# A change to a kernel

A Trainium2 kernel in raw Bass. Each change is traced through the code before it is run; then its result is given, and at the end why.

## The inputs

From the reference program:

~~~python
kernel_name = 'mk_early_fusion_embed_d1_tok_img256_r4_2f1540'
~~~

The reference program's inputs, by name, type and shape:

~~~text
x: float32 [16, 64, 56, 56]
x_txt: int32 [16, 77]
pos_S: int32 [77]
L0_tok_W1: float32 [576, 64]
L0_tok_b1: float32 [64]
L0_tok_W2: float32 [64, 576]
L0_tok_b2: float32 [576]
L0_tok_W3: float32 [576, 64]
L0_tok_b3: float32 [64]
L0_txt_emb_table: float32 [16, 64]
L0_txt_input_weight: float32 [1]
L0_txt_position_weight: float32 [1]
L0_txt_ln1_w: float32 [6, 64]
L0_txt_ln1_b: float32 [6, 64]
L0_txt_ln2_w: float32 [6, 64]
L0_txt_ln2_b: float32 [6, 64]
L0_txt_w1: float32 [6, 64, 256]
L0_txt_b1: float32 [6, 256]
L0_txt_w2: float32 [6, 256, 64]
L0_txt_b2: float32 [6, 64]
L0_txt_lnf_w: float32 [64]
L0_txt_lnf_b: float32 [64]
L0_attn_t: float32 [4]
L0_attn_w_qkv: float32 [64, 384]
L0_attn_mem_kv: float32 [2, 4, 32, 4]
L0_attn_w_out: float32 [128, 64]
L0_attn_b_out: float32 [64]
L0_attn_g_out: float32 [64]
L0_attn_g_pre: float32 [64]
L0_ffn_gate_w: float32 [64, 8]
L0_ffn_gate_b: float32 [8]
L0_ffn_w1: float32 [8, 64, 256]
L0_ffn_b1: float32 [8, 256]
L0_ffn_w2: float32 [8, 256, 64]
L0_ffn_b2: float32 [8, 64]
~~~

## The kernel

This version passes the check below. Parts that the changes do not touch are left out, as marked.

~~~python
from contextlib import ExitStack
import concourse.bass as bass
from concourse import mybir
F32 = mybir.dt.float32
I32 = mybir.dt.int32
ALU = mybir.AluOpType
ACT = mybir.ActivationFunctionType
AX = mybir.AxisListType.X
P = 128
C = 64
NB = 16
HW = 56
# ... lines 13 to 29 left out
LN_EPS = 1e-5
PER_LAYER = NB + 2
CH = 27
CP = N // CH
# ... lines 34 to 37 left out
E = 8
CAP = -(-(5 * TOK) // (4 * E))
ST = 504
SP_ = 126
TILES_E = -(-CAP // ST)
STRIDE = TILES_E * ST
# ... lines 44 to 47 left out
WPK = FF + 2 * C + 3
# ... lines 49 to 58 left out
def early_fusion(nc, x_pad, x_txt, pos_ids, tw1, tb1, tw2, tb2, tw3, tb3, emb, iw, pw, ln1w, ln1b, ln2w, ln2b,
# ... lines 60 to 63 left out
    experts_d = nc.dram_tensor("experts_scratch", (E, P, WPK), F32, kind="Internal").ap()
    used_d = nc.dram_tensor("used_scratch", (CP, 1), I32, kind="Internal").ap()
# ... lines 66 to 69 left out
    with ExitStack() as ctx:
        def sb(name, shape, dt=F32):
            return ctx.enter_context(nc.sbuf_tensor(name, shape, dt))
# ... lines 73 to 148 left out
        toki = sb("toki", [16, NB * SEQ], I32)
        tokf = sb("tokf", [16, NB * SEQ])
        vocab = sb("vocab", [P, 8])
        posi = sb("posi", [P, SEQ], I32)
# ... lines 153 to 160 left out
        X = [sb(f"X{i}", [CP, CH, C]) for i in range(2)]
# ... lines 162 to 167 left out
        SQ3 = sb("SQ3", [CP, CH, C])
        ROW = [sb(f"ROW{i}", [CP, CH, RW]) for i in range(2)]
# ... lines 170 to 173 left out
        nt = sb("nt", [CP, 2 * CH])
        ms = sb("ms", [CP, CH])
        vv = sb("vv", [CP, 2 * CH])
        rr = sb("rr", [CP, 2 * CH])
        vv2 = sb("vv2", [CP, CH])
        rr2 = sb("rr2", [CP, CH])
        vv3 = sb("vv3", [CP, CH])
        rr3 = sb("rr3", [CP, CH])
# ... lines 182 to 207 left out
        SLOT = [sb(f"SLOT{i}", [CP, CH], I32) for i in range(2)]
# ... lines 209 to 217 left out
        IDX = [sb(f"IDX{i}", [SP_, 4], I32) for i in range(4)]
        WE = [sb(f"WE{i}", [P, WPK]) for i in range(4)]
        YTS = sb("YTS", [P, PAIR])
        STARTS = sb("STARTS", [CP, E, TILES_E])
        NUMBER = sb("NUMBER", [CP, E * TILES_E])
        PLACE = sb("PLACE", [CP, 8])
        USED = sb("USED", [CP, E * TILES_E])
        COUNT = sb("COUNT", [CP, E * TILES_E])
        FREE_ = sb("FREE_", [CP, E * TILES_E])
        PICK = sb("PICK", [CP, E * TILES_E])
        TILE = sb("TILE", [CP, 1])
        TILEI = sb("TILEI", [CP, 1], I32)
        names = """consts zeroed dinit
            pa_in0 pa_in1 conv_done relu_done gate_mm tanh_done prod_done mix_mm mix_out mt_done mt_tr st0 st1 h_text
            ln_xc ln_sq ln_var ln_pow ln_out lnd v9_done t_done kx_done xt_done sc_done soft_sub exp_done
            ptr_done pt_done pv_done ao_done aod softd ffw x2_tr x2_cp f1_mm gelu_done f2_mm f2_add
            emb_oh emb_mm embd wts xb_done passed_pe passed_dve passed_pool
            x_in0 x_in1 f_xc f_sq f_var f_pow f_xs f_xn f_xr fd f_tr f_trc f_km f_kmx f_nk f_nkr f_wrow f_em f_emt f_emc f_fx f_fy g_mm g_cp wqd q_g p_lx
# ... lines 236 to 242 stand in the diff
        stored = [z["st0"], z["st1"]]
        x_in = [z["x_in0"], z["x_in1"]]
        scat = [z["s_sc0"], z["s_sc1"]]
        e_in = [z[f"e_in{i}"] for i in range(4)]
        e_sc = [z[f"e_s{i}"] for i in range(4)]
        consts = [(ident[:], ident_d), (w1c[:], tw1), (w2c[:], tw2), (w3c[:], tw3), (b1c[:], tb1), (b2c[:], tb2), (b3c[:], tb3),
                  (bias_t[:], bias_d), (hmask[0:C, :], hmask_d[:, 0:HEADS // 2]), (hmask[C:P, :], hmask_d[:, HEADS // 2:HEADS]), (vocab[:], vocab_d), (toki[:], x_txt), (posi[:], pos_ids),
                  (tabs[:], table_d), (embs[:], emb), (iws[:, 0:1], iw), (iws[:, 1:2], pw), (gpre_s[:], gpre),
                  (WQ[:], wqkv), (memk_s[:], memk), (VM[:], memv), (wout_s[:, 0:C], wout), (bout_s[0:CP, 0:C], bout), (bout_s[CP:P, 0:C], bout[0:P - CP, :]),
                  (gateb[:], gateb_d), (centre[:], centre_d), (boutT_s[:, 0:CP], boutT), (boutT_s[:, CP:P], boutT[:, 0:P - CP]), (goutc_s[:], goutc),
                  (gout_s[:, 0:C], gout), (gate_s[:], gate), (BD[:], bd_d), (TRI[:], tri_d), (KEEP[:], keep_d), (DESC[:], desc_d),
                  (TKN[:], tokn_d), (PLACE[:], vocab_d[0:CP, :]), (lnw[:, 2, :], ln1w[0]), (lnw[:, 3, :], ln1b[0])]
        ALL_CONSTS = 16 * len(consts)
# ... lines 256 to 258 left out
        class Chain:
            def __init__(self, eng, s, base):
                self.eng, self.s, self.base, self.n = eng, s, base, 0
            def after(self, ins, own=False):
                self.n += 1
                ins.then_inc(self.s, 1)
                self.eng.wait_ge(self.s, self.base + self.n)
                if own:
                    self.eng.sem_inc(z["passed_dve"], 1)
# ... lines 268 to 280 left out
        def text_at(l, d, t):
            return l * NB + GB * d + t
        def gate_place(c):
            return 1 + 2 * (c // 2 % 2), HALF * (c % 2)
        LN_STEPS, AO_STEPS, SOFT_STEPS = 5, 2, 2
        def tile_place(l, n):
            return (n, l) if n < NB else (4 + 2 * l + n - NB, GROUPS - 1)
        TA, TB, T2, CTX = 4, 5, 6, 7
        NG = -(-CH // 4)
        XO = HID + 8
        TURNS = -(-NP // 4)
        def chunks(g):
            return range(4 * g, min(4 * g + 4, CH))
        def round_of(r):
# ... lines 295 to 300 stand in the diff
            return [(b - 1, 1 - par, NG + g - n)] if post1 else []
        def all_batches(eng, batch, halves=False):
            def kw(h):
                return dict(h=h) if halves else {}
            batch(-1, 1, grp=False, post1=False, post2=False, **kw(-1))
            batch(0, 0, post1=False, post2=False, **kw(0))
            batch(1, 1, post2=False, **kw(0))
            for k in range(NB // 2 - 2):
                for par in range(2):
                    batch(2 * k + 2 + par, par, **kw(k + 1))
            batch(NB - 2, 0, **kw(NB // 2 - 1))
            batch(NB - 1, 1, pre=False, **kw(NB // 2 - 1))
            batch(NB, 0, grp=False, pre=False, **kw(NB // 2))
            batch(NB + 1, 1, grp=False, pre=False, post1=False, **kw(NB // 2))
# ... lines 315 to 324 left out
        def exists(t, n):
            return not isinstance(t, int) or t >= n
        @block.sync
        def _(sp):
            for dst, src in consts:
                sp.dma_start(dst, src).then_inc(z["consts"], 16)
            def load_tile(par, b, g):
                for half in range(2):
                    rows = slice(C * half, C * half + C)
                    sp.dma_start(PA[par][rows, :], x_pad[b, :, bass.ds(g * (ROWS * PW) + half, 10 * PW)]
                                 ).then_inc(pa_in[par], 16)
                    sp.dma_start(PB[par][rows, :], x_pad[b, :, bass.ds(g * (ROWS * PW) + 2 + half * PW, 8 * PW)]
                                 ).then_inc(pa_in[par], 16)
            def store_tile(i, par, b, g):
                sp.wait_ge(z["mix_out"], i + 1)
                sp.dma_start(h_f[bass.ds(b * (N * C) + g * (TT * C), TT * C)].rearrange("(a p f) -> p a f", a=2, p=TP),
# ... lines 341 to 344 left out
            sp.dma_start(experts_d[:, :, 0:FF], ew1).then_inc(z["wpk"], 16)
            sp.dma_start(experts_d[:, :, W2_AT:B1_AT], ew2.rearrange("e p f c -> e p (f c)")).then_inc(z["wpk"], 16)
            sp.dma_start(experts_d[:, :, B1_AT:B2_AT], eb1).then_inc(z["wpk"], 16)
            for half in range(2):
                sp.dma_start(experts_d[:, C * half:C * half + C, B2_AT:WPK], eb2, allow_slow_non_contiguous=True).then_inc(z["wpk"], 16)
            sp.wait_ge(z["zeroed"], 1)
            def clear_slots(k):
                sp.dma_start(slots_f[bass.ds(k * (P * 357), P * 357)].rearrange("(p f) -> p f", p=P),
# ... lines 353 to 385 left out
            def load_x(b, par):
                sp.dma_start(X[par][:, :, :].rearrange("p j c -> p (j c)"),
                             h_f[bass.ds(b * (N * C), N * C)].rearrange("(p f) -> p f", p=CP)).then_inc(x_in[par], 16)
            def store_h(b, par):
                sp.wait_ge(z["p_h2"], b + 1)
                sp.dma_start(out_f[bass.ds(b * (N * C), N * C)].rearrange("(p j c) -> p j c", p=CP, j=CH),
                             ROW[par][:, :, 0:C]).then_inc(z["o_st"], 16)
            load_x(0, 0)
            load_x(1, 1)
            sp.wait_ge(z["f_xr"], 1)
            load_x(2, 0)
            for k in range(NB // 2 - 2):
                for d in range(1, 3):
                    sp.wait_ge(z["f_xr"], 2 * k + d + 1)
                    load_x(2 * k + d + 2, d % 2)
                    store_h(2 * k + d - 1, 1 - d % 2)
            sp.wait_ge(z["f_xr"], NB - 2)
# ... lines 403 to 425 stand in the diff
            for t in range(WHOLE, LIVE):
                load_r(t, t % 4)
            for q in range(4):
                sp.wait_ge(e_sc[q], 64 * ((LIVE + 3 - q) // 4) + 16)
            sp.wait_ge(z["o_st"], 16 * NB + 16)
        @block.tensor
        def _(pe):
            def wait_first(s, value):
                pe.wait_ge(s, value)
                if not isinstance(value, int):
                    pe.sem_inc(z["passed_pe"], 1)
            def mm(o, w, r, start=True, stop=True):
                return nc.tensor.matmul(o, w, r, start=start, stop=stop)
# ... lines 439 to 535 left out
            def step(l, d, g, chain=True):
                k = l * 2 + d - 1
                for t in range(HALF_STEPS):
                    i, _, _ = tile_at(l, d, t)
                    _, par, rounds = tile_at(l, d, t + 1)
# ... lines 541 to 630 left out
            def key_shift(par, n):
                mm(PS[0:CP, 2, 0:HID * n].rearrange("p (n c) -> p n c", n=n), parts(ONER[:, :]),
                   parts(NKR[par][:, :]).unsqueeze(1).to_broadcast([P, n, HID]), stop=False)
# ... lines 634 to 696 left out
            def batch(b, par, grp=True, pre=True, post1=True, post2=True):
                for g in range(NG):
                    if post1 and g == 0:
# ... lines 700 to 703 left out
                    if post1 and g == 0:
                        pe.wait_ge(z["p_ctc"], b)
                        mm(PS[:, TA, 0:CX], CT[:, :], wout_s[:, :]).then_inc(z["p_m"], 1)
                    if post2 and g == 3:
# ... lines 708 to 715 left out
                    if post1 and 1 <= g < 3:
                        outputs(b, par, 2 * g - 2)
                    if pre and 4 <= g < 6:
                        if g == 4 and post2:
                            pe.wait_ge(z["p_slot"], b - 1)
                        if g == 4 and post1:
# ... lines 722 to 734 left out
                    for bq, pq, gq in lagged(b, par, g, 1, grp, post1):
# ... lines 736 to 739 left out
                    if post1 and 1 <= g < 3:
# ... lines 741 to 749 left out
            def slot(t, q, live=True):
                up = live or t == LIVE
                w = WE[(q + 3) % 4]
                if exists(t, 1) and up:
                    pe.wait_ge(e_in[(q + 3) % 4], rounds_of(t - 1, (q + 3) % 4) if q else rounds_of(t - 1, 3))
                    pe.wait_ge(z["e_xc"], t)
# ... lines 756 to 760 left out
                    last.then_inc(z["e_hm"], 1)
                if exists(t, 2):
                    if exists(t, 3):
                        pe.wait_ge(z["e_yb"], t - 2)
                    wait_first(z["e_yc"], t - 1)
                    for p in range(2):
                        last = nc.tensor.transpose(PS[0:SP_, 7, P * p:P * p + P], YTS[:, SP_ * p:SP_ * p + SP_], ident[:, :])
                    last.then_inc(z["e_y"], 1)
                if live:
                    wait_first(z["e_x"], t + 1)
# ... lines 771 to 774 left out
                    last.then_inc(z["e_xt"], 1)
                if exists(t, 1) and up:
                    for f in range(2):
                        wait_first(z["e_h"], 2 * t - 1 + f)
# ... lines 779 to 781 left out
                    last.then_inc(z["e_ym"], 1)
            pe.wait_ge(z["u_count"], 1)
            mm(PS[0:CP, T2, 0:E], ONES[0:CP, :], CR[:, :]).then_inc(z["u_mm"], 1)
            all_tiles(pe, slot)
        @block.scalar
        def _(act):
# ... lines 788 to 820 left out
            def step(l, d, g, chain=True):
                k = l * 2 + d - 1
                b0 = GB * (1 - g)
                for t in range(HALF_STEPS):
                    i, _, _ = tile_at(l, d, t)
# ... lines 826 to 864 left out
                act.wait_ge(z["f_tr"], TURNS * b + n + 1)
                o = KW * n
                w = min(KW, NP * CP - o)
                fn(XNT[par][:, o:o + w], PS[:, T2, 0:w], ACT.Copy).then_inc(z["f_trc"], 1)
            def copy_q(b, par, g):
                act.wait_ge(z["q_tr"], NG * b + g + 1)
                w = CP * len(chunks(g))
                fn(QT[par][:, 4 * CP * g:4 * CP * g + w], PS[:, T2, 0:w], ACT.Copy).then_inc(z["q_trc"], 1)
            def take_y(b, r):
                n = len(round_of(r))
                act.wait_ge(z["p_y"], 4 * (b - 1) + r + 1)
                y = PS[0:CP, TA, 0:CX * n].rearrange("p (j c) -> p j c", c=CX)
                fn(Y[:, YP * r:YP * r + n, :], y, ACT.Copy)
                fn(SQ2[:, YP * r:YP * r + n, :], y[:, :, 0:C], ACT.Square).then_inc(z["p_yb"], 1)
# ... lines 879 to 885 stand in the diff
                    last = fn(XR[par][:, j, :], X[par][:, j, :], ACT.Identity, bias=XS_[par][:, 1, j:j + 1],
                              scale=XS_[par][:, 0, j:j + 1])
                if j1 == CH:
                    last.then_inc(z["f_xr"], 1)
            def take_kv(b, par, g):
                G = NG * b + g
                u = (par + g) % 2
                n = len(chunks(g))
                act.wait_ge(z["q_mm"], G + 1)
                if not first(G, 2):
                    act.wait_ge(z["q_ctx"], G - 1)
                fn(V[u][:, 0:n, 0:HID], PS[0:CP, 3, 0:HID * n].rearrange("p (n c) -> p n c", n=n), ACT.Copy
                   ).then_inc(z["q_v"], 1)
                fn(EK[u][:, 0:n, :], PS[0:CP, 2, 0:HID * n].rearrange("p (n c) -> p n c", n=n), ACT.Exp
                   ).then_inc(z["q_ek"], 1)
            def batch(b, par, grp=True, pre=True, post1=True, post2=True):
                for g in range(NG):
                    if grp and g == 0:
                        take_kv(b, par, 0)
                        act.wait_ge(z["f_emt"], b + 1)
                        fn(EMT[par][:, :], PS[0:MEM, TB, 0:P], ACT.Copy).then_inc(z["f_emc"], 1)
                    if post1 and 2 <= g < 4:
# ... lines 908 to 914 stand in the diff
                        fn(SQ[:, :, :], XC[:, :, :], ACT.Square).then_inc(z["f_sq"], 1)
                    if post2 and g == 3:
                        act.wait_ge(z["p_d"], b - 1)
                        fn(EX[:, :, :], D[:, :, :], ACT.Exp).then_inc(z["p_ex"], 1)
                    if grp and 2 <= g < 6:
                        if g == 2:
                            act.wait_ge(z["f_xs"], b + 1)
                        if g == 2 and post2:
                            act.wait_ge(z["p_h2"], b - 1)
# ... lines 924 to 930 stand in the diff
                        take_y(b, 2 * g - 2)
                    if grp and g + 1 < NG:
                        take_kv(b, par, g + 1)
                    if grp:
                        G = NG * b + g
                        u = (par + g) % 2
                        n = len(chunks(g))
                        act.wait_ge(z["q_sub"], G + 1)
                        fn(QE[u][:, 0:n, :], QS[u][:, 0:n, :], ACT.Exp).then_inc(z["q_exp"], 1)
# ... lines 940 to 948 stand in the diff
                act.wait_ge(e_in[q], rounds_of(t, q))
                for k4 in range(4):
                    last = fn(RX[q % 2][:, k4, :], R[q][:, k4, 0:C], ACT.Identity, bias=R[q][:, k4, C:C + 1],
                              scale=R[q][:, k4, C + 1:C + 2])
                last.then_inc(z["e_x"], 1)
            def slot(t, q, live=True):
                if exists(t, 2):
                    act.wait_ge(z["e_ym"], t - 1)
                    if exists(t, 3):
                        act.wait_ge(z["e_y"], t - 2)
                    fn(YTS[:, :], PS[:, 6, 0:PAIR], ACT.Identity, bias=WE[(q + 2) % 4][:, FF + 2 * C + 2:WPK]
                       ).then_inc(z["e_yc"], 1)
                if exists(t, 1) and (live or t == LIVE):
                    act.wait_ge(z["e_hm"], t)
                    for f in range(2):
                        bank = 2 + 2 * (1 - q % 2)
                        fn(HE[1 - q % 2][:, f, :, :], PS[:, bank:bank + 2, 256 * f:256 * f + PAIR], ACT.Relu,
                           bias=WE[(q + 3) % 4][:, FF + 2 * C + f:FF + 2 * C + f + 1]).then_inc(z["e_h"], 1)
                if live:
                    act.wait_ge(z["e_xt"], t + 1)
                    fn(XE[q % 2][:, :], PS[:, q % 2, 0:PAIR], ACT.Copy).then_inc(z["e_xc"], 1)
                    if not isinstance(t, int) or t + 1 < LIVE:
# ... lines 971 to 974 left out
        def _(pool):
# ... lines 976 to 978 left out
            for n in range(TILES_E):
# ... lines 980 to 993 left out
                    pool.wait_ge(z["pv_done"], j + 1)
                    gp.tensor_copy(XB[q][:, :, :], XNt[:, b:b + 1, :].to_broadcast([SEQ, 2, C]))
                    gp.tensor_copy(V9[q][:, :, 0:HD], XNt[:, b, :].rearrange("p (h d) -> p h d", h=HEADS)
                                   ).then_inc(z["v9_done"], 1)
                if chain:
                    ln_power(k * 2 + 2, b0, b0 + GB)
            half_layers(pool, step)
            ln_power(4 * LAYERS - 1, GB, NB)
            ln_power(4 * LAYERS, GB, NB)
            def scatter(b, par, js):
                for j in js:
                    gp.indirect_dma_start(out=slots_d[:, :],
                                          out_offset=bass.IndirectOffsetOnAxis(ap=SLOT[par][:, j:j + 1], axis=0),
# ... lines 1007 to 1019 stand in the diff
                    scatter(b - 2, par, range(MOST, CH))
            MOST = 17
            pool.wait_ge(z["wts"], 16 * CLEARS)
            all_batches(pool, batch)
            pool.wait_ge(z["o_st"], 16 * NB + 16)
            def scatter_out(t, q):
                pool.wait_ge(z["e_o"], t + 1)
                if not isinstance(t, int):
                    pool.sem_inc(z["passed_pool"], 1)
                for k4 in range(4):
                    gp.indirect_dma_start(out=out_rows,
                                          out_offset=bass.IndirectOffsetOnAxis(ap=IDX[q][:, k4:k4 + 1], axis=0),
                                          in_=OE[q][:, k4, :], in_offset=None, bounds_check=TOK - 1,
                                          oob_is_err=False).then_inc(e_sc[q], 16)
# ... lines 1034 to 1039 left out
        def _(dve):
            ve = nc.vector
            def bc(ap, shape):
                return ap.to_broadcast(shape)
            LNX = [SEQ, NB, C]
            def ln_centre(n, b0, b1):
                ch = Chain(dve, z["lnd"], n * LN_STEPS)
                ch.after(ve.reduce_sum(st1[:, b0:b1], XS[:, b0:b1, :], AX))
                ch.after(ve.tensor_scalar(st1[:, b0:b1], st1[:, b0:b1], -1.0 / C, None, ALU.mult))
                ve.tensor_tensor(TC_[:, b0:b1, :], XS[:, b0:b1, :], bc(st1[:, b0:b1].unsqueeze(2), [SEQ, b1 - b0, C]),
                                 ALU.add).then_inc(z["ln_xc"], 1)
            def ln_variance(n, b0, b1):
                ch = Chain(dve, z["lnd"], n * LN_STEPS + 2)
                dve.wait_ge(z["ln_sq"], n + 1)
                ch.after(ve.reduce_sum(st2[:, b0:b1], TSQ[:, b0:b1, :], AX))
                ve.tensor_scalar(st2[:, b0:b1], st2[:, b0:b1], 1.0 / C, LN_EPS, ALU.mult, ALU.add
                                 ).then_inc(z["ln_var"], 1)
            def ln_scale(n, w, b0, b1):
                ch = Chain(dve, z["lnd"], n * LN_STEPS + 3)
                shape = [SEQ, b1 - b0, C]
                tc = TC_[:, b0:b1, :]
                dve.wait_ge(z["ln_pow"], n + 1)
                ch.after(ve.tensor_tensor(tc, tc, bc(strs[:, b0:b1].unsqueeze(2), shape), ALU.mult))
                ch.after(ve.tensor_tensor(tc, tc, bc(lnw[:, w:w + 1, :], shape), ALU.mult))
                ve.tensor_tensor(XNt[:, b0:b1, :], tc, bc(lnw[:, w + 1:w + 2, :], shape), ALU.add
# ... lines 1065 to 1073 left out
            def products(i, par, rounds, c0=0, c1=NCH):
                dve.wait_ge(pa_in[par], 64 * rounds)
                for c in range(c0, c1):
                    m = C if c == NCH - 1 else P
                    dve.wait_ge(z["tanh_done"], NCH * i + c + 1)
                    ve.scalar_tensor_tensor(TS[0:m, c, :].rearrange("p (r w) -> p r w", w=HW),
                                            S[0:m, c, :].rearrange("p (r w) -> p r w", w=HW), 1.0, views(par, c),
                                            op0=ALU.add, op1=ALU.mult).then_inc(z["prod_done"], 1)
# ... lines 1082 to 1087 left out
            def attend_out(j, b):
                ch = Chain(dve, z["aod"], j * AO_STEPS)
# ... lines 1090 to 1092 left out
                ch.after(ve.tensor_tensor(AO[:, :, :], o9[:, :, 0:HD], bc(rs[:, :].unsqueeze(2), [SEQ, HEADS, HD]),
                                          ALU.mult))
                xs = XS[:, bass.ds(b, 1), :].rearrange("p o c -> p (o c)")
                ve.tensor_tensor(xs, xs, AO[:, :, :].rearrange("p h d -> p (h d)"), ALU.add).then_inc(z["ao_done"], 1)
            def softmax(j):
                ch = Chain(dve, z["softd"], j * SOFT_STEPS)
                dve.wait_ge(z["sc_done"], j + 1)
                ch.after(ve.tensor_tensor(SB_[:, :, :], PS[0:SEQ, 6:8, 0:HALFS], bias_t[:, :, :], ALU.add))
                s3 = SB_[:, :, :].rearrange("p a (h t) -> p (a h) t", h=4)
                ch.after(ve.reduce_max(mx[:, :], s3, AX))
                ve.tensor_tensor(s3, s3, bc(mx[:, :].unsqueeze(2), [SEQ, HEADS, SEQ]), ALU.subtract
# ... lines 1104 to 1120 left out
            ini = Chain(dve, z["embd"], 0)
# ... lines 1122 to 1139 left out
            for s in range(2):
                o = ve.scalar_tensor_tensor(XS[:, 8 * s:8 * s + 8, :],
                                            PS[0:SEQ, 1 + s, :].rearrange("p (b c) -> p b c", c=C), iws[:, 0:1],
                                            bc(posw[:, :].unsqueeze(1), [SEQ, 8, C]), op0=ALU.mult, op1=ALU.add)
# ... lines 1144 to 1147 left out
            def add_bias2(k, g):
                xs = XS[:, GB * g:GB * g + GB, :]
                ve.tensor_tensor(xs, xs, bc(fb2r[:, :].unsqueeze(1), [SEQ, GB, C]), ALU.add).then_inc(z["xb_done"], 1)
            def add_ffn(k, g):
# ... lines 1152 to 1154 left out
                ve.tensor_tensor(xs, xs, PS[0:SEQ, 6, 0:GB * C].rearrange("p (m c) -> p m c", m=GB), ALU.add
                                 ).then_inc(z["f2_add"], 1)
            def step(l, d, g, chain=True):
                k = l * 2 + d - 1
                b0, b1 = GB * (1 - g), GB * (2 - g)
                for t in range(HALF_STEPS):
# ... lines 1161 to 1163 left out
                    if tt is not None:
                        j = text_at(l, d, tt)
                        dve.wait_ge(z["xt_done"], j + 1)
                        ve.tensor_tensor(KX[:, :, :], bc(XT[:, :].unsqueeze(1), [P, HEADS // 2, SEQ]),
                                         bc(hmask[:, :].unsqueeze(2), [P, HEADS // 2, SEQ]), ALU.mult
# ... lines 1169 to 1224 left out
            MAGIC = float(0x5F3759DF)
# ... lines 1226 to 1235 left out
            mk = Chain(dve, z["crd"], 0)
            mk.after(ve.reduce_max(KM[:, 4:5], memk_s[:, :], AX))
            def heads(t, n):
                return t[:, 0:n, :].rearrange("p n (h d) -> p n h d", h=AH)
            def queries(b, par, g, grp, post1):
# ... lines 1241 to 1243 left out
                before = lagged(b, par, g, 1, grp, post1)
                if grp:
# ... lines 1246 to 1248 left out
                    ve.reduce_max(qm[:, 0:n, :], q4, AX).then_inc(z["q_gd"], 1)
                for _, po, go in before:
                    m, o = len(chunks(go)), (po + go) % 2
                    dve.wait_ge(z["q_exp"], G)
                    ve.reduce_sum(qsum[:, 0:m, :], heads(QE[o], m), AX).then_inc(z["q_gd"], 1)
                if grp:
                    dve.wait_ge(z["q_gd"], count if before else 1)
                    ve.tensor_tensor(heads(QS[u], n), q4, bc(qm[:, 0:n, :].unsqueeze(3), [CP, n, AH, AD]),
                                     ALU.subtract).then_inc(z["q_sub"], 1)
                for _, po, go in before:
                    dve.wait_ge(z["q_gd"], count + 1)
                    ve.reciprocal(rq[:, 0:m, :], qsum[:, 0:m, :]).then_inc(z["q_gd"], 1)
                    dve.wait_ge(z["q_gd"], count + 2)
                    if not first(G, 3):
# ... lines 1263 to 1268 stand in the diff
                ve.reduce_max(KM[:, n:n + 1], PS[:, TA:TB + 1, 0:w], mybir.AxisListType.XY).then_inc(z["f_kmx"], 1)
            def batch(b, par, grp=True, pre=True, post1=True, post2=True, h=0):
                cp, c1, c2 = Chain(dve, z["fd"], (b + 1) * PRE), Chain(dve, z["p1"], (b - 1) * POST1), \
                    Chain(dve, z["p2"], (b - 2) * POST2)
                row1, row2 = ROW[1 - par], ROW[par]
                h2 = row1[:, :, 0:C]
                fs = FS[1 - par]
                for g in range(NG):
                    if post1 and g == 0:
                        dve.wait_ge(z["q_ctx"], NG * b)
                        dve.wait_ge(z["f_fy"], b)
                        ve.tensor_tensor(XG[1 - par][:, :, :], PS[0:CP, CTX, XO:XO + E * CH].rearrange("p (j e) -> p j e", e=E),
                                         bc(FX[1 - par][:, :].unsqueeze(2), BE), ALU.mult).then_inc(z["q_g"], 1)
# ... lines 1282 to 1287 left out
                    if pre and g == 6:
                        max_keys(b + 1, 3)
                        dve.wait_ge(z["f_kmx"], TURNS * (b + 2))
                        cp.after(ve.reduce_max(NK[1 - par][:, :], KM[:, :], AX))
                        cp.after(ve.tensor_scalar(NK[1 - par][:, :], NK[1 - par][:, :], -1.0, None, ALU.mult))
                        cp.after(ve.tensor_scalar(NKP[:, 0:1].bitcast(I32), NK[1 - par][:, :].bitcast(I32), UPPER, None,
# ... lines 1294 to 1296 left out
                    if pre and g == 2:
                        if not (isinstance(b, int) and b < 0):
                            dve.wait_ge(z["f_tr"], TURNS * (b + 1))
                        ve.tensor_tensor(XN[:, CH:CH + 1, :], XC[:, CH - 1:CH, :],
                                         bc(rr[:, 2 * CH - 1:2 * CH].unsqueeze(2), [CP, 1, C]), ALU.mult)
                        ve.tensor_tensor(XN[:, 0:CH, :], XC[:, :, :], bc(rr[:, CH:2 * CH].unsqueeze(2), BX), ALU.mult
                                         ).then_inc(z["f_xn"], 1)
                    if grp or post1 and g == 0:
                        queries(b, par, g, grp, post1)
                    if pre and g == 2:
                        cp.after(ve.reciprocal(FX[1 - par][:, :], rr[:, CH:2 * CH]))
                        dve.wait_ge(z["f_xs"], b + 2)
                        ve.tensor_tensor(FX[1 - par][:, :], FX[1 - par][:, :], XS_[1 - par][:, 0, :], ALU.mult
                                         ).then_inc(z["f_fy"], 1)
                    if post1 and g == 0:
                        dve.wait_ge(z["p_ct"], b)
                        ve.tensor_copy(CT[:, :], PS[:, TA, 0:P]).then_inc(z["p_ctc"], 1)
                    if pre and g == 0:
                        dve.wait_ge(x_in[1 - par], 16 * (h + par + 1))
                        cp.after(ve.reduce_sum(fs[:, :], X[1 - par][:, :, :], AX))
# ... lines 1317 to 1324 stand in the diff
                    if post1 and g == 0:
                        dve.wait_ge(z["p_m"], b)
                        ve.tensor_tensor(MM[:, :], PS[:, TA, 0:CX], bout_s[:, :], ALU.add).then_inc(z["p_mc"], 1)
                    if pre and g == 1:
                        dve.wait_ge(z["f_sq"], b + 2)
                        cp.after(ve.reduce_sum(vv[:, CH:2 * CH], SQ[:, :, :], AX))
                        cp.after(ve.tensor_scalar(vv[:, 0:CH], vv[:, CH:2 * CH], 1.0 / C, LN_EPS, ALU.mult, ALU.add))
                        cp.after(ve.scalar_tensor_tensor(vv[:, CH:2 * CH], vv[:, 0:CH], 1e-24, vv[:, CH:2 * CH],
                                                         op0=ALU.mult, op1=ALU.max))
                        cp.after(ve.tensor_scalar(rr[:, :].bitcast(I32), vv[:, :].bitcast(I32), 1, None,
                                                  ALU.logical_shift_right))
                        cp.after(ve.tensor_scalar(rr[:, :].bitcast(I32), rr[:, :].bitcast(I32), -1.0, MAGIC, ALU.mult,
                                                  ALU.add))
                        for _ in range(3):
                            cp.after(ve.tensor_tensor(nt[:, :], rr[:, :], rr[:, :], ALU.mult))
                            cp.after(ve.scalar_tensor_tensor(nt[:, :], nt[:, :], -0.5, vv[:, :], op0=ALU.mult,
                                                             op1=ALU.mult))
                            cp.after(ve.scalar_tensor_tensor(rr[:, :], nt[:, :], 1.5, rr[:, :], op0=ALU.add,
                                                             op1=ALU.mult))
                        if post1:
                            dve.wait_ge(z["f_xr"], b)
# ... lines 1346 to 1352 stand in the diff
                        c2.after(ve.tensor_tensor(LG[:, :, :], LG[:, :, :], bc(rr3[:, :].unsqueeze(2), BE), ALU.mult))
                        ve.tensor_scalar(TKN[:, :], TKN[:, :], float(N), None, ALU.add)
                        ve.tensor_tensor(LG[:, :, :], LG[:, :, :], bc(gateb[:, :].unsqueeze(1), BE), ALU.add
                                         ).then_inc(z["p_lg"], 1)
                        dve.wait_ge(z["p_lg"], b - 1)
                        lg = LG[:, :, :]
                        c2.after(ve.reduce_max(gs[:, 3, :], lg, AX))
                        ve.tensor_tensor(D[:, :, :], lg, bc(gs[:, 3, :].unsqueeze(2), [CP, CH, E]), ALU.subtract
                                         ).then_inc(z["p_d"], 1)
                        dve.wait_ge(z["p_d"], b - 1)
                        c2.after(ve.scalar_tensor_tensor(CAND[:, :, :], D[:, :, :], 0.0, DESC[:, :, :], op0=ALU.is_ge,
                                                         op1=ALU.mult))
                        c2.after(ve.reduce_max(gs[:, 4, :], CAND[:, :, :], AX))
                        c2.after(ve.tensor_tensor(OH[:, :, :].rearrange("p e j -> p j e"), DESC[:, :, :],
                                                  bc(gs[:, 4, :].unsqueeze(2), [CP, CH, E]), ALU.is_equal))
                        c2.after(ve.tensor_tensor_scan(SC[:, :, :].rearrange("p e j -> p (e j)"), KEEP[:, :],
                                                       OH[:, :, :].rearrange("p e j -> p (e j)"), 0.0, ALU.mult,
                                                       ALU.add))
                        ve.tensor_copy(RT[:, :], SC[:, :, CH - 1]).then_inc(z["p_rt"], 1)
                    if post2 and g == 3:
                        dve.wait_ge(z["p_ex"], b - 1)
                        ve.reduce_sum(gs[:, 5, :], EX[:, :, :], AX).then_inc(z["p_es"], 1)
                        dve.wait_ge(z["p_tri"], b - 1)
                        o = ve.tensor_tensor(CR[:, :], CR[:, :], RT[:, :], ALU.add)
                        if isinstance(b, int) and b == NB + 1:
                            o.then_inc(z["u_count"], 1)
                        c2.after(ve.tensor_tensor(PX[:, :, :], SC[:, :, :],
                                                  bc(PS[0:CP, TB, 0:E].unsqueeze(2), [CP, E, CH]), ALU.add))
                        c2.after(ve.tensor_tensor(PX[:, :, :], PX[:, :, :], OH[:, :, :], ALU.mult))
                        dve.wait_ge(z["p_es"], b - 1)
                        ve.reciprocal(row2[:, :, C + 2], gs[:, 5, :])
                        c2.after(ve.reduce_sum(gs[:, 0, :], PX[:, :, :].rearrange("p e j -> p j e"), AX))
                        ve.tensor_scalar(gs[:, 1, :], gs[:, 0, :], float(CAP), float(FAR), ALU.is_gt, ALU.mult)
                        ve.tensor_scalar(gs[:, 2, :], gs[:, 4, :], -float(STRIDE), float(E * STRIDE - 1), ALU.mult,
                                         ALU.add).then_inc(z["p_t2"], 1)
                        dve.wait_ge(z["p_t2"], b - 1)
                        c2.after(ve.tensor_tensor(gs[:, 2, :], gs[:, 2, :], gs[:, 0, :], ALU.add))
                        ve.tensor_tensor(SLOT[par][:, :], gs[:, 2, :], gs[:, 1, :], ALU.add).then_inc(z["p_slot"], 1)
                        assert c2.n == POST2, c2.n
# ... lines 1392 to 1398 stand in the diff
                    if post1 and g == 4:
                        dve.wait_ge(z["p_yb"], 4 * b)
                        ve.tensor_tensor(Y[:, :, 0:C], Y[:, :, 0:C], bc(gout_s[:, 0:C].unsqueeze(1), BX), ALU.mult
                                         ).then_inc(z["p_yg"], 1)
# ... lines 1403 to 1409 stand in the diff
                        dve.wait_ge(scat[1 - par], (h + par - 1) * (16 * CH) + 16)
                        dve.wait_ge(z["o_st"], b * 16)
                        dve.wait_ge(z["f_xr"], b)
                        dve.wait_ge(z["p_yn"], b)
                        ve.tensor_tensor(h2, Y[:, :, 0:C], XR[1 - par][:, :, :], ALU.add).then_inc(z["p_h2"], 1)
                        dve.wait_ge(z["q_g"], b)
# ... lines 1416 to 1421 stand in the diff
                        assert cp.n == PRE, cp.n
            all_batches(dve, batch, halves=True)
            ud = Chain(dve, z["ud"], 0)
            tiles = E * TILES_E
            ud.after(ve.tensor_scalar(NUMBER[:, :], STARTS[:, :, :].rearrange("p e n -> p (e n)"), 0.0, 1.0, ALU.mult, ALU.add))
            ve.tensor_copy(PICK[:, :], NUMBER[:, :])
            ud.after(ve.memset(FREE_[:, :], 0.0))
            ud.after(ve.tensor_tensor_scan(NUMBER[:, :], PICK[:, :], PICK[:, :], 0.0, ALU.mult, ALU.add))
            dve.wait_ge(z["u_mm"], 1)
            ud.after(ve.tensor_tensor(USED[:, :].rearrange("p (e n) -> p e n", e=E),
                                      bc(PS[0:CP, T2, 0:E].unsqueeze(2), [CP, E, TILES_E]), STARTS[:, :, :], ALU.is_gt))
            ud.after(ve.tensor_tensor_scan(COUNT[:, :], PICK[:, :], USED[:, :], 0.0, ALU.mult, ALU.add))
            ud.after(ve.tensor_scalar(FREE_[:, :], COUNT[:, :], -1.0, COUNT[:, tiles - 1:tiles], ALU.mult, ALU.add))
            ud.after(ve.tensor_tensor(FREE_[:, :], FREE_[:, :], NUMBER[:, :], ALU.add))
            ud.after(ve.tensor_tensor(COUNT[:, :], COUNT[:, :], FREE_[:, :], ALU.subtract))
            ud.after(ve.tensor_tensor(COUNT[:, :], COUNT[:, :], USED[:, :], ALU.mult))
            ud.after(ve.tensor_tensor(COUNT[:, :], COUNT[:, :], FREE_[:, :], ALU.add))
            ud.after(ve.tensor_scalar(COUNT[:, :], COUNT[:, :], -1.0, PLACE[:, 0:1], ALU.add, ALU.is_equal))
            ud.after(ve.tensor_tensor(PICK[:, :], COUNT[:, :], NUMBER[:, :], ALU.mult))
            ud.after(ve.reduce_sum(TILE[:, :], PICK[:, :], AX))
            ve.tensor_scalar(TILEI[:, :], TILE[:, :], -1.0, None, ALU.add).then_inc(z["u_out"], 1)
            XS4 = [SP_, 4, C]
            EXP = 6
            def slot(t, q, live=True):
# ... lines 1446 to 1448 left out
                ch = Chain(dve, z["ed"], (t - 2) * EXP)
                dve.wait_ge(e_in[r], rounds_of(t - 2, r))
                ve.tensor_scalar(t0[:, :], R[r][:, :, C + 3], 0.0, float(FAR), ALU.is_equal, ALU.mult)
                ch.after(ve.tensor_scalar(t1[:, :], R[r][:, :, C + 3], -1.0, None, ALU.add))
                dve.wait_ge(e_sc[r], 16 * (t - 2 - r) + 16)
                ve.tensor_tensor(IDX[r][:, :], t0[:, :], t1[:, :], ALU.add)
                dve.wait_ge(z["e_y"], t - 1)
                ve.tensor_tensor(YE[:, :, :], PS[0:SP_, 7, 0:4 * C].rearrange("p (j c) -> p j c", c=C),
                                 bc(R[r][:, :, C + 2:C + 3], XS4), ALU.mult).then_inc(z["e_yb"], 1)
                dve.wait_ge(z["e_yb"], t - 1)
# ... lines 1459 to 1464 left out
                ch.after(ve.copy_predicated(CE[:, :, :], FM[:, :, :].bitcast(I32), YE[:, :, :]))
                ve.tensor_tensor(OE[r][:, :, :], CE[:, :, :], R[r][:, :, 0:C], ALU.add).then_inc(z["e_o"], 1)
                assert ch.n == EXP, ch.n
            all_tiles(dve, slot)
def kernel(**inputs):
# ... lines 1470 to 1474 left out
    def rep(a, n):
        return np.ascontiguousarray(np.broadcast_to(a[None], (n,) + a.shape))
# ... lines 1477 to 1479 left out
    def rows_of(w):
        w = w.reshape(C, 9, -1)
        o = np.zeros((P, NCH, w.shape[2]), f32)
# ... lines 1483 to 1500 left out
    def each(a, n):
        return np.ascontiguousarray(np.broadcast_to(a[:, None], (a.shape[0], n, a.shape[1])))
# ... lines 1503 to 1537 left out
    for name, a in ins.items():
        a = np.ascontiguousarray(a)
        arrays["in_" + name] = a
        args[name] = nc.dram_tensor("in_" + name, a.shape, mybir.dt.from_np(a.dtype), kind="ExternalInput").ap()
# ... lines 1542 to 1545 left out
~~~

## The check

Each version is built for the chip and then run in the instruction-level simulator with its race detector on. The run must end, and the outputs must be finite and agree with the reference within bounds. A version can fail by a data race, a semaphore race, a deadlock, NaN or inf, wrong values, a read of memory that it has not written, or a refusal by the build. The simulator fills memory that was never written with NaN and refuses most reads of bytes that still belong to an earlier tile.

## Change 1, to the kernel above

~~~diff
--- before.py
+++ after.py
@@ -236,7 +236,7 @@
             q_mm q_st q_kh q_ek q_v q_sub q_exp q_n q_tr q_trc q_gd q_ctx
             p_cn p_ct p_ctc p_m p_mc p_y p_yb p_yg p_ss p_pow p_yn p_h2 p_ms p_v2s p_v3 p_pw3
             p_lg p_d p_ex p_rt p_tri p_slot p_es p_t2 p1 p2 o_st s_sc0 s_sc1 crd
-            e_in0 e_in1 e_in2 e_in3 e_x e_xt e_xc e_h e_hm e_ym e_yc e_yb e_y e_o ed wpk u_count u_mm ud u_out u_st e_s0 e_s1 e_s2 e_s3""".split()
+            e_in0 e_in1 e_in2 e_in3 e_x e_xt e_xc e_h e_hm e_ym e_yc e_yb e_y e_o ed tl wpk u_count u_mm ud u_out u_st e_s0 e_s1 e_s2 e_s3""".split()
         z = {n: sem(n) for n in names}
         block = ctx.enter_context(nc.Block())
         pa_in = [z["pa_in0"], z["pa_in1"]]
@@ -295,6 +295,9 @@
             return range(YP * r, min(YP * r + YP, CH))
         def first(G, n):
             return isinstance(G, int) and G < n
+        MOST_ACT = 18
+        def is_last(b):
+            return isinstance(b, int) and b >= NB
         def lagged(b, par, g, n, grp, post1):
             if g >= n:
                 return [(b, par, g - n)] if grp else []
@@ -403,23 +406,30 @@
             load_x(NB - 1, 1)
             for b in range(NB - 4, NB):
                 store_h(b, b % 2)
-            def load_r(i, q):
-                tile = sp.value_load(used_d[bass.ds(i, 1), 0:1], min_val=0, max_val=E * TILES_E - 1)
-                e = tile // TILES_E
-                if not isinstance(i, int) or i >= 4:
-                    sp.wait_ge(z["e_o"], i - 3)
+            def tile_number(i):
+                return sp.value_load(used_d[bass.ds(i, 1), 0:1], min_val=0, max_val=E * TILES_E - 1)
+            def load_experts(tile, q):
+                sp.dma_start(WE[q][:, :], experts_d[tile // TILES_E]).then_inc(e_in[q], 16)
+            def load_rows(tile, q):
                 sp.dma_start(R[q][:, :, :].rearrange("p j c -> p (j c)"),
                              slots_f[bass.ds(tile * (ST * RW), ST * RW)].rearrange("(p f) -> p f", p=SP_)
                              ).then_inc(e_in[q], 16)
-                sp.dma_start(WE[q][:, :], experts_d[e]).then_inc(e_in[q], 16)
+            def load_r(i, q):
+                tile = tile_number(i)
+                sp.wait_ge(z["e_o"], i - 3)
+                load_rows(tile, q)
+                load_experts(tile, q)
             sp.wait_ge(z["wpk"], 80)
             sp.wait_ge(z["u_out"], 1)
             sp.dma_start(used_d[:, :], TILEI[:, :]).then_inc(z["u_st"], 16)
             sp.wait_ge(z["u_st"], 16)
+            firsts = [tile_number(q) for q in range(4)]
+            for q in range(4):
+                load_experts(firsts[q], q)
             for par in range(2):
                 sp.wait_ge(scat[par], 16 * CH * (NB // 2) + 16)
             for q in range(4):
-                load_r(q, q)
+                load_rows(firsts[q], q)
             with sp.Fori(1, WHOLE // 4) as k:
                 for q in range(4):
                     load_r(k * 4 + q, q)
@@ -879,7 +889,7 @@
             def square_h2(par, j0, j1):
                 for j in range(j0, j1):
                     last = fn(SQ3[:, j, :], ROW[par][:, j, 0:C], ACT.Square, bias=ms[:, j:j + 1], accum_out=vv3[:, j:j + 1])
-                if j1 == CH:
+                if j1 in (CH, MOST_ACT):
                     last.then_inc(z["p_v2s"], 1)
             def residual(b, par, j0, j1):
                 for j in range(j0, j1):
@@ -908,7 +918,7 @@
                         take_y(b, 2 * g - 3)
                     for bq, pq, gq in lagged(b, par, g, 2, grp, post1):
                         copy_q(bq, pq, gq)
-                    if post2 and g == 0:
+                    if post2 and g == 0 and b <= NB:
                         square_h2(par, 13, 20)
                     if pre and g == 1:
                         act.wait_ge(z["f_xc"], b + 2)
@@ -924,7 +934,7 @@
                         residual(b, par, YP * (g - 2), min(YP * (g - 1), CH))
                     if post1 and g == 6:
                         act.wait_ge(z["p_ms"], b)
-                        square_h2(1 - par, 0, 7)
+                        square_h2(1 - par, 0, 7 if b < NB else MOST_ACT)
                     if pre and 2 <= g < 6:
                         copy_x(b + 1, 1 - par, g - 2)
                     if post1 and 1 <= g < 3:
@@ -940,9 +950,9 @@
                     if pre and g == 6:
                         act.wait_ge(z["f_nk"], b + 2)
                         fn(EM[:, :], memk_s[:, :], ACT.Exp, bias=NK[1 - par][:, :]).then_inc(z["f_em"], 1)
-                    if post2 and g == 0:
+                    if post2 and g == 0 and b <= NB:
                         square_h2(par, 20, CH)
-                    if post1 and g == 6:
+                    if post1 and g == 6 and b < NB:
                         square_h2(1 - par, 7, 13)
             all_batches(act, batch)
             def normalise(t, q):
@@ -1007,13 +1017,13 @@
                                           in_=ROW[par][:, j, :], in_offset=None, bounds_check=SLOTS - 1,
                                           oob_is_err=False).then_inc(scat[par], 16)
             def batch(b, par, grp=True, pre=True, post1=True, post2=True):
-                if post1:
+                if post1 and not is_last(b):
                     pool.wait_ge(z["p_ss"], b)
                     gp.tensor_tensor(rr2[:, :], vv2[:, :], halfneg[0:CP, 0:CH], ALU.pow).then_inc(z["p_pow"], 1)
                 if post2:
                     pool.wait_ge(z["p_slot"], b - 1)
                     scatter(b - 2, par, range(0, MOST))
-                if post1:
+                if post1 and not is_last(b):
                     pool.wait_ge(z["p_v3"], b)
                     gp.tensor_tensor(rr3[:, :], vv3[:, :], halfneg[0:CP, 0:CH], ALU.pow).then_inc(z["p_pw3"], 1)
                 if post2:
@@ -1263,6 +1273,15 @@
                         dve.wait_ge(z["q_tr"], G - 2)
                     ve.tensor_tensor(heads(QN[o], m), heads(QE[o], m), bc(rq[:, 0:m, :].unsqueeze(3), [CP, m, AH, AD]),
                                      ALU.mult).then_inc(z["q_n"], 1)
+            tail = Chain(dve, z["tl"], 0)
+            def inverse_root(o, v):
+                n = nt[:, 0:CH]
+                tail.after(ve.tensor_scalar(o.bitcast(I32), v.bitcast(I32), 1, None, ALU.logical_shift_right))
+                tail.after(ve.tensor_scalar(o.bitcast(I32), o.bitcast(I32), -1.0, MAGIC, ALU.mult, ALU.add))
+                for _ in range(3):
+                    tail.after(ve.tensor_tensor(n, o, o, ALU.mult))
+                    tail.after(ve.scalar_tensor_tensor(n, n, -0.5, v, op0=ALU.mult, op1=ALU.mult))
+                    tail.after(ve.scalar_tensor_tensor(o, n, 1.5, o, op0=ALU.add, op1=ALU.mult))
             def max_keys(b, n):
                 w = min(KW, NP * CP - KW * n)
                 dve.wait_ge(z["f_km"], TURNS * b + n + 1)
@@ -1317,8 +1336,12 @@
                         cp.after(ve.tensor_scalar(fs[:, :], fs[:, :], -1.0 / C, None, ALU.mult))
                     if post2 and g == 1:
                         dve.wait_ge(z["p_v2s"], b - 1)
-                        ve.tensor_scalar(vv3[:, :], vv3[:, :], 1.0 / C, LN_EPS, ALU.mult, ALU.add
-                                         ).then_inc(z["p_v3"], 1)
+                        o = ve.tensor_scalar(vv3[:, :], vv3[:, :], 1.0 / C, LN_EPS, ALU.mult, ALU.add)
+                        if is_last(b):
+                            tail.after(o)
+                            inverse_root(rr3[:, :], vv3[:, :])
+                        else:
+                            o.then_inc(z["p_v3"], 1)
                     if pre and g == 0:
                         ve.tensor_tensor(XC[:, :, :], X[1 - par][:, :, :], bc(fs[:, :].unsqueeze(2), BX), ALU.add
                                          ).then_inc(z["f_xc"], 1)
@@ -1346,7 +1369,8 @@
                         ve.tensor_scalar(XS_[1 - par][:, 0, :], rr[:, 0:CH], 1.0, None, ALU.add)
                         ve.tensor_tensor(XS_[1 - par][:, 1, :], rr[:, 0:CH], fs[:, :], ALU.mult).then_inc(z["f_xs"], 1)
                     if post2 and g == 2:
-                        dve.wait_ge(z["p_pw3"], b - 1)
+                        if not is_last(b):
+                            dve.wait_ge(z["p_pw3"], b - 1)
                         ve.tensor_tensor(row2[:, :, C], ms[:, :], rr3[:, :], ALU.mult)
                         ve.tensor_copy(row2[:, :, C + 1], rr3[:, :])
                         ve.tensor_copy(row2[:, :, C + 3], TKN[:, :])
@@ -1392,7 +1416,12 @@
                     if post1 and g == 3:
                         dve.wait_ge(z["p_yb"], 4 * b)
                         c1.after(ve.reduce_sum(vv2[:, :], SQ2[:, :, :], AX))
-                        ve.tensor_scalar(vv2[:, :], vv2[:, :], 1e-24, None, ALU.max).then_inc(z["p_ss"], 1)
+                        o = ve.tensor_scalar(vv2[:, :], vv2[:, :], 1e-24, None, ALU.max)
+                        if is_last(b):
+                            tail.after(o)
+                            inverse_root(rr2[:, :], vv2[:, :])
+                        else:
+                            o.then_inc(z["p_ss"], 1)
                         assert c1.n == POST1, c1.n
                     if pre and g == 4:
                         max_keys(b + 1, 0)
@@ -1403,7 +1432,8 @@
                     if pre and g == 5:
                         max_keys(b + 1, 2)
                     if post1 and g == 5:
-                        dve.wait_ge(z["p_pow"], b)
+                        if not is_last(b):
+                            dve.wait_ge(z["p_pow"], b)
                         dve.wait_ge(z["p_yg"], b)
                         ve.tensor_tensor(Y[:, :, :], Y[:, :, :], bc(rr2[:, :].unsqueeze(2), [CP, CH, CX]), ALU.mult
                                          ).then_inc(z["p_yn"], 1)
@@ -1416,6 +1446,13 @@
                         ve.tensor_tensor(LG[:, :, :], XG[1 - par][:, :, :], Y[:, :, C:C + E], ALU.add)
                         ve.tensor_tensor(ms[:, :], fsp[:, :], Y[:, :, C + E], ALU.subtract).then_inc(z["p_ms"], 1)
                         dve.wait_ge(z["p_ms"], b)
+                        if is_last(b):
+                            rest = SQ3[:, MOST_ACT:CH, :]
+                            shape = [CP, CH - MOST_ACT, C]
+                            tail.after(ve.tensor_tensor(rest, row1[:, MOST_ACT:CH, 0:C],
+                                                        bc(ms[:, MOST_ACT:CH].unsqueeze(2), shape), ALU.add))
+                            tail.after(ve.tensor_tensor(rest, rest, rest, ALU.mult))
+                            tail.after(ve.reduce_sum(vv3[:, MOST_ACT:CH], rest, AX))
                     if pre and g == 6:
                         dve.wait_ge(z["f_nkr"], b + 2)
                         ve.tensor_copy(parts(NKR[1 - par][0:2, 0:P]), PS[0:2, TA, 0:P]).then_inc(z["f_wrow"], 1)
~~~

### Trace

1. The diff, hunk by hunk.
 - Names: one new semaphore, `tl`.
 - Helpers: `MOST_ACT = 18`, and `is_last(b)`, true for a Python int b >= NB = 16.
 - Sync: `load_r` is split. The first four `WE[q]` loads (on `e_in[q]`) move ahead of the `scat` waits, and the `R[q]` loads stay behind them. Four values `firsts` are held.
 - ACT: `square_h2` also increments `p_v2s` at j1 == 18. The pieces 13:20 and 20:27 run only for b <= 16, 7:13 only for b < 16, and the first piece becomes 0:18 at b = 16.
 - Pool: both pow blocks (vv2 to rr2 with `p_pow`, vv3 to rr3 with `p_pw3`) are skipped when `is_last(b)`.
 - DVE: a `tail` chain on `tl` and `inverse_root`, using nt[:, 0:27].
 - DVE post2 g 1: for b >= 16, `p_v3` is not incremented and rr3 is computed locally.
 - DVE post2 g 2: the `p_pw3` wait is dropped for b >= 16.
 - DVE post1 g 3 and g 5: the same for `p_ss` and `p_pow`.
 - DVE after `p_ms`: for b = 16, SQ3[:, 18:27] and vv3[:, 18:27] are computed on DVE.

2. Batch sequence from `all_batches`: b = -1, 0, 1, then 2..13, 14, 15, 16, 17. The call for 15 is `batch(NB - 1, 1, pre=False, ...)`, so post1 and post2 keep their default True. The call for 16 has post1 and post2 on; the call for 17 has only post2. Hence post1 runs for b = 1..16 and post2 for b = 2..17.

3. Expert loads. Are early WE writes ordered? WE[q] has no earlier tenant in the printed lines, and `sp.wait_ge(z["wpk"], 80)` precedes the load, so the source in DRAM is complete. Each `e_in[q]` still receives 32 for round zero. A consumer waiting for the full count sees both transfers; the body of `rounds_of` is left out, but the total per round is unchanged. `load_r` now always waits e_o >= i - 3, and its callers start at i = 4, giving 1.

4. `p_v2s` counts. In the old code each post2 batch b = 2..17 gave one increment at g 0, 16 in all. Now b = 2..16 give 15 through `square_h2(par, 20, CH)`, and b = 16 gives one more through 0:18. DVE at b = 17 waits for 16 and can get it. Other calls end at 7, 13 and 20, so j1 == 18 adds no stray increment.

5. `p_ss` and `p_pow`. DVE increments `p_ss` at post1 batches 1..15, 15 times. Pool waits `p_ss` >= b in its batches 1..15. These match, with DVE and Pool both using the same batch b for the same image. At b = 16 both sides are skipped, and DVE makes rr2 after `tail.after(o)`. Closed.

6. `p_v3` and `p_pw3`. Do the two sides again use the same b? On DVE the increment sits in `if post2 and g == 1`, after `dve.wait_ge(z["p_v2s"], b - 1)`. Batch b therefore produces increment number b - 1: batch 2 gives 1, batch 9 gives 8, batch 15 gives 14. Previously batch 16 gave 15 and batch 17 gave 16.
 Pool does its rr3 work under `if post1 and not is_last(b)` with `pool.wait_ge(z["p_v3"], b)`. Pool batch b is thus served by DVE batch b + 1: Pool 1 by DVE 2, Pool 8 by DVE 9, Pool 14 by DVE 15, Pool 15 by DVE 16.

7. Apply the new condition. DVE omits the increment for b = 16 and b = 17, so `p_v3` ends at 14. Pool omits the wait only for b = 16. Pool batch 15 has post1 on and `is_last(15)` false, so it executes `pool.wait_ge(z["p_v3"], 15)`. The largest value is 14. Could another printed line raise `p_v3`? Its only increment is `o.then_inc(z["p_v3"], 1)` in the else branch; `tail` raises `tl`. The wait is never met.

8. What hangs behind it? Pool batch 15 still owes `scatter(b - 2, par, range(MOST, CH))` for image 13, ten scatters on `scat[1]`. DVE batch 16 has par 0, h 8, and waits `scat[1 - par]` >= 7 * 432 + 16 = 3040. Odd images 1..13 give seven full sets only if those ten are issued. With initial 16 the count stops at 3030 in scatter terms of 6 * 432 + 272 + 16 units.

9. The last figure in step 8 needs correcting. The threshold is (8 + 0 - 1) * (16 * 27) + 16 = 3040. Available is 6 * 432 + 17 * 16 + 16 = 2592 + 272 + 16 = 2880. The shortfall is 160, the ten missing scatters. So DVE stops in batch 16 too, before `p_h2` reaches 16. Sync's `store_h(15, 1)` waits for `p_h2` >= 16 and stops as well.

10. Can something fail earlier? DVE batch 16 overwrites vv3 and rr3 at g 1. Pool's last use of them, in batch 14, was confirmed by DVE batch 15's wait `p_pw3` >= 14. ACT's vv3 writes for image 14 are covered by `p_v2s` >= 15. DVE's own earlier reads of rr3 in batch 15 are followed by later DVE increments and waits on `p2`. No unordered access appears there.

11. New operands. `inverse_root` repeats on [CP, 27] tiles the bitcast shift and multiply-add already written for rr. All of it is fp32 or int32 in SBUF on VectorE, and each step waits on `tl`. The first rr3 input follows `tail.after(o)`, so it is not stale; the Trainium skill's VectorE page says the DRAIN after an op does not make a same-engine read-after-write safe, and a semaphore does. SQ3[:, 18:27] on DVE is disjoint from ACT's 0:18, and ACT's previous SQ3 writes were covered by `p_v2s`.

12. Weighing. The expert prefetch and the rr2 tail hold. The rr3 tail is off by one batch between Pool and DVE: Pool batch 15 needs a 15th `p_v3` that DVE batch 16 no longer issues. No schedule avoids it, and nothing found precedes it. The run is expected to stop with Pool waiting on `p_v3`, DVE on `scat[1]` and Sync on `p_h2`.

Verdict before the run: it deadlocks (chance of passing: 3 in 100).

### Result

The version deadlocked.

~~~text
DeadlockException: Deadlock detected!
simulate(): machine quiescent with 35 timeline(s) still parked — deadlock:
  core 0 I-1101: parked on SemWait { wait: SyncWait { sync_type: semaphore, id: 201, ant_name: Some("p_h2"), wait_mode: sem_ge_imm, wait_value: Some(16), wait_reg: None }, receive_overhead_ns: 0 }
  core 0 I-13726: parked on SemWait { wait: SyncWait { sync_type: semaphore, id: 209, ant_name: Some("p_rt"), wait_mode: sem_ge_imm, wait_value: Some(16), wait_reg: None }, receive_overhead_ns: 29 }
  core 0 I-18456: parked on SemWait { wait: SyncWait { sync_type: semaphore, id: 202, ant_name: Some("p_ms"), wait_mode: sem_ge_imm, wait_value: Some(16), wait_reg: None }, receive_overhead_ns: 8 }
[cut]
~~~

## Trying a fix

Step 7 found it: `p_v3` ends at 14 while Pool batch 15 waits for 15. The printed waits `p_h2` 16 and `p_ms` 16 lie behind DVE's stop in batch 16; the message is cut. Post2 lags by one, so its increment and `p_pw3` wait need `is_last(b - 1)`.

~~~diff
--- before.py
+++ after.py
@@ -1338,5 +1338,5 @@
                         dve.wait_ge(z["p_v2s"], b - 1)
                         o = ve.tensor_scalar(vv3[:, :], vv3[:, :], 1.0 / C, LN_EPS, ALU.mult, ALU.add)
-                        if is_last(b):
+                        if is_last(b - 1):
                             tail.after(o)
                             inverse_root(rr3[:, :], vv3[:, :])
@@ -1370,5 +1370,5 @@
                         ve.tensor_tensor(XS_[1 - par][:, 1, :], rr[:, 0:CH], fs[:, :], ALU.mult).then_inc(z["f_xs"], 1)
                     if post2 and g == 2:
-                        if not is_last(b):
+                        if not is_last(b - 1):
                             dve.wait_ge(z["p_pw3"], b - 1)
                         ve.tensor_tensor(row2[:, :, C], ms[:, :], rr3[:, :], ALU.mult)
~~~

DVE batch 16 now raises `p_v3` to 15, Pool batch 15 answers with `p_pw3` 15, and DVE waits for it before the tail rewrites vv3[:, 18:27]. Batch 17 alone computes rr3 locally for image 15, which Pool batch 16 skips. The `tail` chain keeps one order of increments and waits. The remaining risk is a fault hidden behind the deadlock, in the held `firsts` values, the early WE loads or left-out lines; it looks small. Chance of passing: 87 in 100.

The patched version passed the check.

The run confirms the cause, and the check found no second fault behind the deadlock; the patched version was not run on a chip. The patch cures the fault. It gives up only the local `rr3` of DVE batch 16, which goes back to Pool; image 15's stays on DVE. Pool's own guard, made to end at batch 14, is the other place to mend. Neither hunk was tested alone.

## Why change 1 failed

The rule comes from the code: a wait for at least a count needs increments that add up to that count, and each increment of `p_v3` adds 1. Before the change DVE raised `p_v3` in every post2 batch, 2 to 17, which gave 16 increments for Pool's waits 1 to 16. A chip would hang too (not run); the Trainium skill's page on debugging hangs lists unsatisfiable semaphore waits as a cause.

The trace in hindsight. The forecast was right, by the real cause. Steps 6 and 7 decided it.

Step 8 is false in "the count stops at 3030": 6 * 432 + 17 * 16 + 16 = 2880, which step 9 gives, with the shortfall of 160. The starting 16 on `scat` rests on a left-out line, though the thresholds ending in + 16 suggest it. Step 3 left the body of `rounds_of` unseen.

The result confirms the stop at `p_h2` >= 16. The patched version keeps the expert prefetch, the `rr2` tail and DVE's share of the squares for image 15, so the check raised no objection to any of them; that settles nothing about a chip.

To carry over. When the last iterations of a software pipeline drop a handshake, count increments and waits per engine over the final batches. The same guard on b can name different images where one engine runs the stage a batch later than the other.
